# A change to a kernel

A Trainium2 kernel in Tile for eight cores. Each change is traced through the code before it is run; then its result is given, and at the end why.

## The inputs

From the reference program:

~~~python
kernel_name = 'mk_seq_postln_d1_jaxref_r8_f66fdf'
~~~

The reference program's inputs, by name, type and shape, before any split over the cores:

~~~text
L0_attn_x: bfloat16 [1, 2048, 128]
L0_attn_Wq: bfloat16 [128, 128]
L0_attn_bq: bfloat16 [128]
L0_attn_Wk: bfloat16 [128, 128]
L0_attn_bk: bfloat16 [128]
L0_attn_Wv: bfloat16 [128, 128]
L0_attn_bv: bfloat16 [128]
L0_attn_Wo: bfloat16 [128, 128]
L0_attn_bo: bfloat16 [128]
L0_ffn_router_w: bfloat16 [8, 128]
L0_ffn_expert_gate: bfloat16 [8, 128, 256]
L0_ffn_expert_up: bfloat16 [8, 128, 256]
L0_ffn_expert_down: bfloat16 [8, 256, 128]
L0_ffn_shared_gate: bfloat16 [128, 256]
L0_ffn_shared_up: bfloat16 [128, 256]
L0_ffn_shared_down: bfloat16 [256, 128]
~~~

## The kernel

This version passes the check below. Lines that stand in the diff are not repeated here, as marked.

~~~python
from concourse import mybir, bass
import contextlib
BF = mybir.dt.bfloat16
F32 = mybir.dt.float32
ACTF = mybir.ActivationFunctionType
OP = mybir.AluOpType
AX = mybir.AxisListType
PSUM = bass.MemoryType.PSUM
ET = mybir.EngineType
def input_shard_spec():
    return {}
def kernel(tc, ins, outs):
    nc = tc.nc
    x = ins["L0_attn_x"][0]
    out = outs[0][0]
# ... lines 16 to 28 stand in the diff
        ident = cst.tile([128, 128], BF, name="ident")
        nc.gpsimd.affine_select(out=ident[:], in_=ones[:], pattern=[[-1, 128]], compare_op=OP.is_equal,
                                fill=0.0, base=0, channel_multiplier=1)
        hm16 = cst.tile([128, 16], F32, name="hm16")
        nc.gpsimd.memset(hm16[:], 1.0)
        nc.gpsimd.affine_select(out=hm16[:], in_=hm16[:], pattern=[[-8, 16]], compare_op=OP.is_ge,
                                fill=0.0, base=0, channel_multiplier=1)
        nc.gpsimd.affine_select(out=hm16[:], in_=hm16[:], pattern=[[8, 16]], compare_op=OP.is_ge,
                                fill=0.0, base=7, channel_multiplier=-1)
        cm = cst.tile([128, 4, 128], BF, name="cm")
        nc.gpsimd.memset(cm[:], 0.0)
        nc.gpsimd.affine_select(out=cm[:], in_=cm[:], pattern=[[0, 4], [1, 128]], compare_op=OP.is_ge,
                                fill=-1.0e38, base=0, channel_multiplier=-1)
        xd = cst.tile([128, 9, 128], BF, name="xd")
        xs = cst.tile([128, 8, 128], BF, name="xs")
        wraw = cst.tile([128, 4, 128], BF, name="wraw")
        bcol = cst.tile([128, 4], BF, name="bcol")
        with tc.manual_schedule(engines={ET.SP, ET.Activation}):
            nc.scalar.dma_start(out=wraw[:, 0, :], in_=ins["L0_attn_Wq"][:, :])
            nc.scalar.dma_start(out=wraw[:, 1, :], in_=ins["L0_attn_Wk"][:, :])
            nc.scalar.dma_start(out=bcol[:, 0:1], in_=ins["L0_attn_bq"].rearrange("(p o) -> p o", o=1))
            nc.scalar.dma_start(out=bcol[:, 1:2], in_=ins["L0_attn_bk"].rearrange("(p o) -> p o", o=1))
# ... lines 51 to 62 stand in the diff
            nc.sync.dma_start(out=bor[:], in_=ins["L0_attn_bo"].rearrange("(o f) -> o f", o=1))
            nc.sync.dma_start(out=bcol[:, 2:3], in_=ins["L0_attn_bv"].rearrange("(p o) -> p o", o=1))
            nc.sync.dma_start(out=bcol[:, 3:4], in_=ins["L0_attn_bo"].rearrange("(p o) -> p o", o=1))
            GU = cst.tile([128, 9, 512], BF, name="GU")
            DN = cst.tile([128, 9, 2, 128], BF, name="DN")
            nc.sync.dma_start(out=GU[:, 0:8, 0:256], in_=ins["L0_ffn_expert_gate"].rearrange("e d f -> d e f"))
            nc.sync.dma_start(out=GU[:, 0:8, 256:512], in_=ins["L0_ffn_expert_up"].rearrange("e d f -> d e f"))
            nc.sync.dma_start(out=GU[:, 8, 0:256], in_=ins["L0_ffn_shared_gate"][:, :])
            nc.sync.dma_start(out=GU[:, 8, 256:512], in_=ins["L0_ffn_shared_up"][:, :])
            nc.sync.dma_start(out=DN[:, 0:8], in_=ins["L0_ffn_expert_down"].rearrange("e (p t) d -> p e t d", t=2))
            nc.sync.dma_start(out=DN[:, 8], in_=ins["L0_ffn_shared_down"].rearrange("(p t) d -> p t d", t=2))
        with tc.manual_schedule(engines={ET.PE, ET.Activation, ET.DVE, ET.Pool}):
            strip = cst.tile([128, 17], F32, name="strip")
            nc.vector.memset(strip[:, 0:8], 1.0)
# ... lines 77 to 89 stand in the diff
            nc.gpsimd.memset(mhalf[:], -0.5)
            iota8 = cst.tile([128, 8], F32, name="iota8")
            nc.gpsimd.iota(iota8[:], [[1, 8]], base=0, channel_multiplier=0, allow_small_or_imprecise_dtypes=True)
            nc.gpsimd.memset(vs[:, :, :, 8:9], 1.0)
            nc.gpsimd.tensor_copy(out=va[:, :, :, 8], in_=am[:].unsqueeze(2).broadcast_to([128, 9, 16]))
# ... lines 95 to 132 stand in the diff
                for i, s_ in enumerate(srcs):
                    nc.tensor.matmul(p[:, i].rearrange("p h d -> p (h d)"), s_, wT[:, 2, :], start=True, stop=True)
                for dst, m in outs_:
                    if m is None:
                        nc.vector.tensor_copy(out=dst, in_=p[:])
# ... lines 138 to 152 stand in the diff
                make_v([xdT[:, 0, :]], [(va[:, 0:1, :, 0:8], None)])
            def v_b():
                make_v([xdT[:, 8, :]], [(va[:, 8:9, :, 9:17], None)])
# ... lines 156 to 168 stand in the diff
            R1 = cst.tile([128, 136], BF, name="R1")
            R2 = cst.tile([128, 136], BF, name="R2")
            R4 = cst.tile([128, 8], BF, name="R4")
            R5 = cst.tile([1, 2, 136], BF, name="R5")
            def hilo(src, hi, lo, tmpname):
# ... lines 174 to 179 stand in the diff
                nc.vector.tensor_copy(out=wof[:], in_=pw[:])
                sm = cst.tile([128, 1], F32, name="wosum")
                nc.vector.tensor_reduce(out=sm[:], in_=wof[:], axis=AX.X, op=OP.add)
                nc.vector.tensor_scalar(out=sm[:], in0=sm[:], scalar1=1.0 / 128.0, scalar2=None, op0=OP.mult)
                nc.vector.tensor_scalar(out=wof[:], in0=wof[:], scalar1=sm[:, 0:1], scalar2=None, op0=OP.subtract)
                hilo(wof[:], R1[:, 0:128], R2[:, 0:128], "wo")
            rc = cst.tile([8, 128], F32, name="rc")
            rch = cst.tile([8, 2, 128], BF, name="rch")
            def prep_r1():
                sm = cst.tile([8, 1], F32, name="rsum")
                nc.vector.tensor_reduce(out=sm[:], in_=rw[:], axis=AX.X, op=OP.add)
                nc.vector.tensor_scalar(out=sm[:], in0=sm[:], scalar1=1.0 / 128.0, scalar2=None, op0=OP.mult)
                nc.vector.tensor_scalar(out=rc[:], in0=rw[:], scalar1=sm[:, 0:1], scalar2=None, op0=OP.subtract)
                hilo(rc[:], rch[:, 0, :], rch[:, 1, :], "r")
                sb = cst.tile([1, 1], F32, name="bsum")
                nc.vector.tensor_reduce(out=sb[:], in_=bor[:], axis=AX.X, op=OP.add)
                nc.vector.tensor_scalar(out=sb[:], in0=sb[:], scalar1=1.0 / 128.0, scalar2=None, op0=OP.mult)
                bf = cst.tile([1, 128], F32, name="bof")
                nc.vector.tensor_scalar(out=bf[:], in0=bor[:], scalar1=sb[:, 0:1], scalar2=None, op0=OP.subtract)
                hilo(bf[:], R5[:, 0, 0:128], R5[:, 1, 0:128], "b")
            def prep_r2():
                pr = ps_m.tile([128, 2, 8], BF, name="pr", tag="m")
                for i in range(2):
                    nc.tensor.transpose(out=pr[:, i, :], in_=rch[:, i, :], identity=ident[0:8, 0:8])
                nc.vector.tensor_copy(out=R3[:, 128:136], in_=pr[:, 0, :])
                nc.vector.tensor_copy(out=R4[:], in_=pr[:, 1, :])
            def prep_r3():
                pw = ps_m.tile([128, 16], F32, name="pwr", tag="m")
                nc.tensor.matmul(pw[:, 0:8], wraw[:, 3, :], R3[:, 128:136], start=True, stop=False)
                nc.tensor.matmul(pw[:, 0:8], wraw[:, 3, :], R4[:], start=False, stop=True)
                pb = ps_m.tile([1, 8], F32, name="pbr", tag="m")
                nc.tensor.matmul(pb[:], bcol[:, 3:4], R3[:, 128:136], start=True, stop=False)
                nc.tensor.matmul(pb[:], bcol[:, 3:4], R4[:], start=False, stop=True)
                wr = cst.tile([128, 8], F32, name="wr")
                nc.vector.tensor_copy(out=wr[:], in_=pw[:, 0:8])
                hilo(wr[:], R1[:, 128:136], R2[:, 128:136], "wr")
# ... lines 216 to 441 stand in the diff
            (recv,) = cc.sems
            cc.remote_dma_broadcast_einops(every[:].rearrange("p r a f -> p r (a f)"), ysend[:].rearrange("p a f -> p (a f)"),
                                           remote_sem=recv, repeat="R p f -> S p R f")
            cc.wait_inc(recv, 16, acquire=[every[:]])
        ov = out.rearrange("(n p) f -> p n f", p=128)
        nc.sync.dma_start(out=ov[:, 8:16, :], in_=every[:, :, 1, :])
        for r in range(8):
            eng = nc.scalar if r % 2 else nc.sync
            eng.dma_start(out=ov[:, 7 - r, :], in_=every[:, r, 0, :])
~~~

## The check

Each version is built for the chip and then run in the instruction-level simulator with its race detector on. The run must end, and the outputs must be finite and agree with the reference within bounds. A version can fail by a data race, a semaphore race, a deadlock, NaN or inf, wrong values, a read of memory that it has not written, or a refusal by the build. The simulator fills memory that was never written with NaN and refuses most reads of bytes that still belong to an earlier tile. Tile gives a tile its slot at its first write; tiles of one tag take their slots in the order in which the code first writes them, while other ready work may be reordered; a deadlock over slots is found when the kernel is built.

## Change 1, to the kernel above

~~~diff
--- before.py
+++ after.py
@@ -16,13 +16,14 @@
     SC = 1.0 / (8.0 ** 0.5)
     pid = nc.sync.partition_id()
     pidv = nc.vector.partition_id()
+    pidt = nc.tensor.partition_id()
     es = contextlib.ExitStack()
     with es:
         cst = es.enter_context(tc.tile_pool(name="cst", bufs=1))
         wk = es.enter_context(tc.tile_pool(name="wk", bufs=2))
         pp = es.enter_context(tc.tile_pool(name="pp", bufs=4))
         ps_s = es.enter_context(tc.tile_pool(name="ps_s", bufs=2, space=PSUM))
-        ps_m = es.enter_context(tc.tile_pool(name="ps_m", bufs=2, space=PSUM))
+        ps_m = es.enter_context(tc.tile_pool(name="ps_m", bufs=3, space=PSUM))
         ps_a = es.enter_context(tc.tile_pool(name="ps_a", bufs=1, space=PSUM))
         ones = cst.tile([128, 128], BF, name="ones")
         nc.gpsimd.memset(ones[:], 1.0)
@@ -51,12 +52,12 @@
             nc.scalar.dma_start(out=wraw[:, 2, :], in_=ins["L0_attn_Wv"][:, :])
             nc.sync.dma_start(out=xd[:, 0, :], in_=x[bass.ds((7 - pid) * 128, 128), :])
             nc.sync.dma_start(out=xd[:, 8, :], in_=x[bass.ds((8 + pid) * 128, 128), :])
+            nc.scalar.dma_start(out=wraw[:, 3, :], in_=ins["L0_attn_Wo"][:, :])
             nc.scalar.dma_start(out=xs[:], in_=x[0:1024, :].rearrange("(p j) f -> p j f", p=128))
             for s in range(1, 8):
                 off = ((s - 1) + ((s + pid) // 8) * (1 + pid)) * 128
                 off = nc.sync.snap(off, min_val=0, max_val=1920)
                 nc.sync.dma_start(out=xd[:, s, :], in_=x[bass.ds(off, 128), :])
-            nc.sync.dma_start(out=wraw[:, 3, :], in_=ins["L0_attn_Wo"][:, :])
             rw = cst.tile([8, 128], BF, name="rw")
             nc.sync.dma_start(out=rw[:], in_=ins["L0_ffn_router_w"][:, :])
             bor = cst.tile([1, 128], BF, name="bor")
@@ -77,13 +78,15 @@
             nc.vector.memset(strip[:, 8:17], 0.0)
             am = cst.tile([128, 9], F32, name="am")
             bm = cst.tile([128, 9], F32, name="bm")
-            hm = cst.tile([128, 4], F32, name="hm")
             va = cst.tile([128, 9, 16, 18], BF, name="va")
             vs = cst.tile([128, 8, 16, 9], BF, name="vs")
-            bcf = cst.tile([128, 2], F32, name="bcf")
+            bcf = cst.tile([128, 3], F32, name="bcf")
+            dum = cst.tile([128, 512], BF, name="dum")
+            nc.vector.memset(dum[:], 0.0)
             nc.vector.tensor_copy(out=am[:], in_=strip[:, bass.ds(pidv, 9)])
             nc.vector.tensor_scalar(out=bm[:], in0=am[:], scalar1=-1.0, scalar2=1.0, op0=OP.mult, op1=OP.add)
-            nc.vector.tensor_reduce(out=hm[:], in_=hm16[:].rearrange("p (g h) -> p h g", g=4), axis=AX.X, op=OP.add)
+            hmx = cst.tile([128, 16, 128], BF, name="hmx")
+            nc.vector.tensor_copy(out=hmx[:], in_=hm16[:].unsqueeze(2).broadcast_to([128, 16, 128]))
             warm = cst.tile([128, 1], F32, name="warm")
             nc.scalar.activation(out=warm[:], in_=hm16[:, 0:1], func=ACTF.Exp)
             mhalf = cst.tile([128, 1], F32, name="mhalf")
@@ -95,38 +98,41 @@
             nc.gpsimd.tensor_copy(out=va[:, :, :, 17], in_=bm[:].unsqueeze(2).broadcast_to([128, 9, 16]))
             R3 = cst.tile([128, 136], BF, name="R3")
             nc.gpsimd.tensor_scalar(out=R3[:, 0:128], in0=ident[:], scalar1=-1.0 / 128.0, scalar2=1.0, op0=OP.add, op1=OP.mult)
+            id4 = cst.tile([128, 128, 4], BF, name="id4")
+            nc.gpsimd.tensor_copy(out=id4[:], in_=ident[:].unsqueeze(2).broadcast_to([128, 128, 4]))
             wT = cst.tile([128, 3, 128], BF, name="wT")
             xdT = cst.tile([128, 9, 128], BF, name="xdT")
             xsT = cst.tile([128, 8, 128], BF, name="xsT")
             kts = cst.tile([128, 8, 128], BF, name="kts")
-            ktA = cst.tile([128, 9, 128], BF, name="ktA")
-            ktB = cst.tile([128, 9, 128], BF, name="ktB")
-            bdq = cst.tile([128, 2, 4, 128], BF, name="bdq")
+            ktd = cst.tile([128, 9, 128], BF, name="ktd")
+            bdq = cst.tile([128, 2, 16, 128], BF, name="bdq")
+            qb = cst.tile([128, 2, 128], BF, name="qb")
+            sels = {s_: nc.tensor.snap((s_ + pidt) // 8, min_val=0, max_val=1) for s_ in range(1, 8)}
+            def dummy(n, w=512):
+                for _ in range(n):
+                    pz = ps_m.tile([128, 512], F32, name="pz", tag="m")
+                    nc.tensor.matmul(pz[:, 0:w], dum[:, 0:128], dum[:, 0:w], start=True, stop=True)
             def transposes(dst, srcs):
                 n = len(srcs)
                 pt = ps_m.tile([128, n, 128], BF, name="pt", tag="m")
                 for i, s_ in enumerate(srcs):
                     nc.tensor.transpose(out=pt[:, i, :], in_=s_, identity=ident[:])
                 nc.vector.tensor_copy(out=dst, in_=pt[:])
-            def make_q(which, slot):
+            def q_proj(which, slot):
                 p = ps_m.tile([128, 128], F32, name="pq", tag="m")
                 nc.tensor.matmul(p[:], wT[:, 0, :], xdT[:, slot, :], start=True, stop=True)
-                nc.vector.scalar_tensor_tensor(out=bdq[:, which], in0=p[:].unsqueeze(1).broadcast_to([128, 4, 128]),
-                                               scalar=bcf[:, 0:1], in1=hm[:].unsqueeze(2).broadcast_to([128, 4, 128]),
-                                               op0=OP.add, op1=OP.mult)
+                nc.vector.tensor_scalar(out=qb[:, which, :], in0=p[:], scalar1=bcf[:, 0:1], scalar2=None, op0=OP.add)
+            def q_bd(which, lo, hi):
+                nc.vector.tensor_tensor(out=bdq[:, which, lo:hi, :], in0=qb[:, which, :].unsqueeze(1).broadcast_to([128, hi - lo, 128]),
+                                        in1=hmx[:, lo:hi, :], op=OP.mult)
             def make_k1(slot, dst):
                 p = ps_m.tile([128, 128], F32, name="pk1", tag="m")
                 nc.tensor.matmul(p[:], wT[:, 1, :], xdT[:, slot, :], start=True, stop=True)
                 nc.scalar.activation(out=dst, in_=p[:], func=ACTF.Identity, bias=bcf[:, 1:2])
-            def make_k(src, n, outs_):
+            def make_k(src, n, dst):
                 p = ps_m.tile([128, n, 128], F32, name="pk", tag="m")
                 nc.tensor.matmul(p[:].rearrange("p n t -> p (n t)"), wT[:, 1, :], src.rearrange("p n t -> p (n t)"), start=True, stop=True)
-                for dst, m in outs_:
-                    if m is None:
-                        nc.vector.tensor_scalar(out=dst, in0=p[:], scalar1=bcf[:, 1:2], scalar2=None, op0=OP.add)
-                    else:
-                        nc.vector.scalar_tensor_tensor(out=dst, in0=p[:], scalar=bcf[:, 1:2],
-                                                       in1=m.unsqueeze(2).broadcast_to([128, n, 128]), op0=OP.add, op1=OP.mult)
+                nc.vector.tensor_scalar(out=dst, in0=p[:], scalar1=bcf[:, 1:2], scalar2=None, op0=OP.add)
             def make_v(srcs, outs_):
                 n = len(srcs)
                 p = ps_m.tile([128, n, 16, 8], F32, name="pv", tag="m")
@@ -138,15 +144,22 @@
                     else:
                         nc.vector.tensor_tensor(out=dst, in0=p[:], in1=m.unsqueeze(2).unsqueeze(3).broadcast_to([128, n, 16, 8]), op=OP.mult)
             def head():
+                dummy(6)
                 transposes(wT[:, 0:2, :], [wraw[:, 0, :], wraw[:, 1, :]])
-                nc.vector.tensor_copy(out=bcf[:], in_=bcol[:, 0:2])
+                nc.vector.tensor_copy(out=bcf[:, 0:2], in_=bcol[:, 0:2])
                 transposes(xdT[:, 0:1, :], [xd[:, 0, :]])
-                make_q(0, 0)
-                make_k1(0, ktA[:, 0, :])
+                q_proj(0, 0)
+                make_k1(0, ktd[:, 0, :])
+                q_bd(0, 0, 4)
+                q_bd(0, 4, 8)
             def head_b():
+                q_bd(0, 8, 16)
                 transposes(xdT[:, 8:9, :], [xd[:, 8, :]])
-                make_q(1, 8)
-                make_k1(8, ktB[:, 8, :])
+                q_proj(1, 8)
+                make_k1(8, ktd[:, 8, :])
+                q_bd(1, 0, 8)
+            def bd2():
+                q_bd(1, 8, 16)
             def wv():
                 transposes(wT[:, 2:3, :], [wraw[:, 2, :]])
             def v_a():
@@ -156,13 +169,13 @@
             def st_t(lo, hi):
                 return lambda: transposes(xsT[:, lo:hi, :], [xs[:, s, :] for s in range(lo, hi)])
             def st_k(lo, hi):
-                return lambda: make_k(xsT[:, lo:hi, :], hi - lo, [(kts[:, lo:hi, :], None)])
+                return lambda: make_k(xsT[:, lo:hi, :], hi - lo, kts[:, lo:hi, :])
             def st_v(lo, hi):
                 return lambda: make_v([xsT[:, s, :] for s in range(lo, hi)], [(vs[:, lo:hi, :, 0:8], None)])
             def mx_t(lo, hi):
                 return lambda: transposes(xdT[:, lo:hi, :], [xd[:, s, :] for s in range(lo, hi)])
             def mx_k(lo, hi):
-                return lambda: make_k(xdT[:, lo:hi, :], hi - lo, [(ktA[:, lo:hi, :], am[:, lo:hi]), (ktB[:, lo:hi, :], bm[:, lo:hi])])
+                return lambda: make_k(xdT[:, lo:hi, :], hi - lo, ktd[:, lo:hi, :])
             def mx_v(lo, hi):
                 return lambda: make_v([xdT[:, s, :] for s in range(lo, hi)],
                                       [(va[:, lo:hi, :, 0:8], am[:, lo:hi]), (va[:, lo:hi, :, 9:17], bm[:, lo:hi])])
@@ -174,6 +187,7 @@
                 nc.vector.tensor_copy(out=hi, in_=src)
                 nc.vector.tensor_tensor(out=lo, in0=src, in1=hi, op=OP.subtract)
             def prep_wo():
+                nc.vector.tensor_copy(out=bcf[:, 2:3], in_=bcol[:, 2:3])
                 pw = ps_m.tile([128, 128], BF, name="pw", tag="m")
                 nc.tensor.transpose(out=pw[:], in_=wraw[:, 3, :], identity=ident[:])
                 wof = cst.tile([128, 128], F32, name="wof")
@@ -216,226 +230,265 @@
                 br = cst.tile([1, 8], F32, name="br")
                 nc.vector.tensor_copy(out=br[:], in_=pb[:])
                 hilo(br[:], R5[:, 0, 128:136], R5[:, 1, 128:136], "br")
-            accM = ps_a.tile([128, 16, 18], F32, name="accM")
-            accB = ps_a.tile([128, 16, 9], F32, name="accB")
+            acc = ps_a.tile([128, 16, 18], F32, name="acc")
             ysend = cst.tile([128, 2, 128], BF, name="ysend")
             units = []
-            def add_slot(qk, vaug, acc, first=False, last=False, diag=False):
+            def add_slot(qs, kt, vaug, cols, first=False, last=False, diag=False):
                 for u in range(2):
-                    units.append((qk, vaug, acc, first, last, diag, u))
-            add_slot([(0, ktA[:, 0, :])], va[:, 0, :, 0:9], accM[:, :, 0:9], first=True, diag=True)
-            add_slot([(1, ktB[:, 8, :])], va[:, 8, :, 9:18], accB, first=True, diag=True)
-            for s in (0, 1):
-                add_slot([(1, kts[:, s, :])], vs[:, s], accB)
+                    units.append((qs, kt, vaug, cols, first, last, diag, u))
+            add_slot(0, ktd[:, 0, :], va[:, 0, :, 0:9], slice(0, 9), first=True, diag=True)
+            add_slot(1, ktd[:, 8, :], va[:, 8, :, 9:18], slice(9, 18), diag=True)
             for s in range(1, 8):
-                add_slot([(0, ktA[:, s, :]), (1, ktB[:, s, :])], va[:, s], accM, last=(s == 7))
-            for s in range(2, 8):
-                add_slot([(1, kts[:, s, :])], vs[:, s], accB, last=(s == 7))
+                add_slot(bass.ds(sels[s], 1), ktd[:, s, :], va[:, s], slice(0, 18))
+            for s in range(8):
+                add_slot(1, kts[:, s, :], vs[:, s], slice(9, 18), last=(s == 7))
             NU = len(units)
             sps, pts = {}, {}
             def QK(i):
-                qk, vaug, acc, first, last, diag, u = units[i]
+                qs, kt, vaug, cols, first, last, diag, u = units[i]
                 sp = ps_s.tile([128, 2, 512], F32, name="sp", tag="s")
                 sps[i] = sp
                 if diag:
                     for gg in range(2):
                         nc.tensor.matmul(sp[:, gg, :], ident[:], cm[:].rearrange("p h q -> p (h q)"), start=True, stop=False,
                                          skip_group_check=True)
-                for k, (wq, kt) in enumerate(qk):
-                    for gg in range(2):
-                        g = 2 * u + gg
-                        r = slice(32 * g, 32 * g + 32)
-                        nc.tensor.matmul(sp[:, gg, :], kt[r, :], bdq[r, wq].rearrange("p h q -> p (h q)"),
-                                         start=(k == 0 and not diag), stop=(k == len(qk) - 1), skip_group_check=True)
+                for gg in range(2):
+                    h0 = 8 * u + 4 * gg
+                    if isinstance(qs, int):
+                        rhs = bdq[:, qs, h0:h0 + 4, :].rearrange("p h q -> p (h q)")
+                    else:
+                        rhs = bdq[:, qs, h0:h0 + 4, :].rearrange("p o h q -> p (o h q)")
+                    nc.tensor.matmul(sp[:, gg, :], kt, rhs, start=not diag, stop=True, skip_group_check=True)
             def EXP(i):
                 pt = pp.tile([128, 8, 128], BF, name="pt_", tag="p")
                 pts[i] = pt
                 nc.scalar.activation(out=pt[:].rearrange("p h q -> p (h q)"), in_=sps.pop(i)[:].rearrange("p g c -> p (g c)"),
                                      func=ACTF.Exp, scale=SC)
             def PV(i):
-                qk, vaug, acc, first, last, diag, u = units[i]
+                qs, kt, vaug, cols, first, last, diag, u = units[i]
                 pt = pts.pop(i)
                 for h in range(8):
                     H = 8 * u + h
-                    nc.tensor.matmul(acc[:, H, :], pt[:, h, :], vaug[:, H, :],
+                    nc.tensor.matmul(acc[:, H, cols], pt[:, h, :], vaug[:, H, :],
                                      start=(first and H == 0), stop=(last and H == 15), skip_group_check=True)
-            def tail(which, fin):
-                T = {}
+            class Tail:
+                pass
+            def mk_tail(which):
+                T = Tail()
                 slot_x = 0 if which == 0 else 8
-                def small(name, w=1):
-                    return wk.tile([128, w], F32, name=name)
-                def rstd(src_var, nm):
+                last = which == 1
+                def small(name, w=1, dt=F32):
+                    return wk.tile([128, w], dt, name=name)
+                def rstd(var, nm):
                     ve = small("ve" + nm)
-                    nc.gpsimd.tensor_scalar(out=ve[:], in0=src_var, scalar1=1e-5, scalar2=1.0, op0=OP.add, op1=OP.mult)
+                    nc.vector.tensor_scalar(out=ve[:], in0=var, scalar1=1e-5, scalar2=None, op0=OP.add)
                     rs = small("rs" + nm)
                     nc.gpsimd.tensor_tensor(out=rs[:], in0=ve[:], in1=mhalf[:], op=OP.pow)
                     return rs
-                def t0():
-                    num = T["num"] = fin()
+                def norm():
+                    num = acc[:, :, 9 * which:9 * which + 9]
                     rin = small("rin", 16)
                     nc.vector.reciprocal(out=rin[:], in_=num[:, :, 8])
-                    at = T["at"] = wk.tile([128, 16, 8], BF, name="at")
-                    nc.vector.tensor_tensor(out=at[:], in0=num[:, :, 0:8], in1=rin[:].unsqueeze(2).broadcast_to([128, 16, 8]), op=OP.mult)
-                def t1():
+                    T.at = wk.tile([128, 16, 8], BF, name="at")
+                    nc.vector.tensor_tensor(out=T.at[:], in0=num[:, :, 0:8], in1=rin[:].unsqueeze(2).broadcast_to([128, 16, 8]), op=OP.mult)
+                def att_t():
                     pT = ps_m.tile([128, 128], BF, name="pT", tag="m")
-                    nc.tensor.transpose(out=pT[:], in_=T["at"][:].rearrange("p h d -> p (h d)"), identity=ident[:])
-                    atT = T["atT"] = wk.tile([128, 128], BF, name="atT")
-                    nc.vector.tensor_scalar(out=atT[:], in0=pT[:], scalar1=bcol_f[:, 0:1], scalar2=None, op0=OP.add)
-                def t2():
-                    py = T["py"] = ps_m.tile([128, 136], F32, name="py", tag="m")
-                    nc.tensor.matmul(py[:], xdT[:, slot_x, :], R3[:], start=True, stop=False, skip_group_check=True)
-                    nc.tensor.matmul(py[:, 128:136], xdT[:, slot_x, :], R4[:], start=False, stop=False, skip_group_check=True)
+                    nc.tensor.transpose(out=pT[:], in_=T.at[:].rearrange("p h d -> p (h d)"), identity=ident[:])
+                    T.atT = wk.tile([128, 128], BF, name="atT")
+                    nc.vector.tensor_scalar(out=T.atT[:], in0=pT[:], scalar1=bcf[:, 2:3], scalar2=None, op0=OP.add)
+                def pre():
+                    T.py = ps_m.tile([128, 136], F32, name="py", tag="m")
+                    nc.tensor.matmul(T.py[:], xdT[:, slot_x, :], R3[:], start=True, stop=False, skip_group_check=True)
+                    nc.tensor.matmul(T.py[:, 128:136], xdT[:, slot_x, :], R4[:], start=False, stop=False, skip_group_check=True)
                     for i in range(2):
-                        nc.tensor.matmul(py[:], ones[0:1, :], R5[:, i, :], start=False, stop=False, skip_group_check=True)
-                    nc.tensor.matmul(py[:], T["atT"][:], R1[:], start=False, stop=False, skip_group_check=True)
-                    nc.tensor.matmul(py[:], T["atT"][:], R2[:], start=False, stop=True, skip_group_check=True)
-                    mx = T["mx"] = small("mx", 8)
-                    nc.vector.max(out=mx[:], in_=py[:, 128:136])
+                        nc.tensor.matmul(T.py[:], ones[0:1, :], R5[:, i, :], start=False, stop=False, skip_group_check=True)
+                def proj():
+                    nc.tensor.matmul(T.py[:], T.atT[:], R1[:], start=False, stop=False, skip_group_check=True)
+                    nc.tensor.matmul(T.py[:], T.atT[:], R2[:], start=False, stop=True, skip_group_check=True)
+                def yb():
+                    T.yb = wk.tile([128, 128], BF, name="yb")
+                    if last:
+                        nc.scalar.copy(out=T.yb[:], in_=T.py[:, 0:128])
+                    else:
+                        nc.vector.tensor_copy(out=T.yb[:], in_=T.py[:, 0:128])
+                def route():
+                    T.mx = small("mx", 8)
+                    nc.vector.max(out=T.mx[:], in_=T.py[:, 128:136])
                     ix = wk.tile([128, 8], mybir.dt.uint32, name="ix")
-                    nc.vector.max_index(out=ix[:], in_max=mx[:], in_values=py[:, 128:136])
-                    yb = T["yb"] = wk.tile([128, 128], BF, name="yb")
-                    nc.vector.tensor_copy(out=yb[:], in_=py[:, 0:128])
-                    ixf = small("ixf")
-                    nc.vector.tensor_copy(out=ixf[:], in_=ix[:, 0:1])
-                    oh = small("oh", 8)
-                    nc.vector.tensor_scalar(out=oh[:], in0=iota8[:], scalar1=ixf[:, 0:1], scalar2=None, op0=OP.is_equal)
-                    D1 = T["D1"] = wk.tile([128, 8, 128], BF, name="D1")
-                    for e in range(8):
-                        nc.vector.tensor_scalar(out=D1[:, e, :], in0=ident[:], scalar1=oh[:, e:e + 1], scalar2=None, op0=OP.mult)
+                    nc.vector.max_index(out=ix[:], in_max=T.mx[:], in_values=T.py[:, 128:136])
+                    oh = small("oh", 8, BF)
+                    nc.vector.tensor_tensor(out=oh[:], in0=iota8[:], in1=ix[:, 0:1].broadcast_to([128, 8]), op=OP.is_equal)
+                    T.D1 = wk.tile([128, 2, 128, 4], BF, name="D1")
+                    for hf in range(2):
+                        nc.vector.tensor_tensor(out=T.D1[:, hf], in0=id4[:], in1=oh[:, 4 * hf:4 * hf + 4].unsqueeze(1).broadcast_to([128, 128, 4]),
+                                                op=OP.mult)
+                def ln1():
                     st = small("st1", 6)
-                    nc.vector.bn_stats(out=st[:], in_=py[:, 0:128])
+                    nc.vector.bn_stats(out=st[:], in_=T.py[:, 0:128])
                     mv = small("mv1", 2)
                     nc.vector.bn_aggr(out=mv[:], in_=st[:])
-                    rs = T["rs"] = rstd(mv[:, 1:2], "1")
-                def t2b():
-                    rs = T["rs"]
-                    x1 = T["x1"] = wk.tile([128, 128], F32, name="x1")
-                    nc.vector.tensor_scalar(out=x1[:], in0=T["py"][:, 0:128], scalar1=rs[:, 0:1], scalar2=None, op0=OP.mult)
-                    c = T["c"] = small("c", 4)
-                    nc.vector.tensor_scalar(out=c[:, 0:1], in0=rs[:], scalar1=0.5, scalar2=None, op0=OP.mult)
-                    nc.vector.tensor_tensor(out=c[:, 1:2], in0=c[:, 0:1], in1=rs[:], op=OP.mult)
-                    th = small("th")
-                    nc.scalar.activation(out=th[:], in_=T["mx"][:, 0:1], func=ACTF.Tanh, scale=c[:, 0:1])
-                    sg = small("sg")
-                    nc.vector.tensor_scalar(out=sg[:], in0=th[:], scalar1=0.5, scalar2=0.5, op0=OP.mult, op1=OP.add)
-                    nc.vector.tensor_tensor(out=c[:, 2:3], in0=c[:, 0:1], in1=sg[:], op=OP.mult)
-                    nc.vector.scalar_tensor_tensor(out=c[:, 3:4], in0=c[:, 2:3], scalar=2.0, in1=c[:, 2:3], op0=OP.mult, op1=OP.mult)
-                def t3(hf):
+                    T.rs = rstd(mv[:, 1:2], "1")
+                def ln1b():
+                    c = T.c = small("c", 6)
+                    nc.vector.tensor_scalar(out=c[:, 0:1], in0=T.rs[:], scalar1=0.5, scalar2=None, op0=OP.mult)
+                    T.x1 = wk.tile([128, 128], F32, name="x1")
+                    if not last:
+                        nc.vector.tensor_tensor(out=c[:, 1:2], in0=c[:, 0:1], in1=T.rs[:], op=OP.mult)
+                    nc.vector.tensor_scalar(out=T.x1[:], in0=T.py[:, 0:128], scalar1=T.rs[:, 0:1], scalar2=None, op0=OP.mult)
+                def score():
+                    T.th = small("th")
+                    nc.scalar.activation(out=T.th[:], in_=T.mx[:, 0:1], func=ACTF.Tanh, scale=T.c[:, 0:1])
+                def score_b():
+                    c = T.c
+                    if last:
+                        nc.vector.scalar_tensor_tensor(out=c[:, 5:6], in0=T.th[:], scalar=1.0, in1=c[:, 0:1], op0=OP.add, op1=OP.mult)
+                    else:
+                        nc.vector.scalar_tensor_tensor(out=c[:, 5:6], in0=T.th[:], scalar=1.0, in1=c[:, 0:1], op0=OP.add, op1=OP.mult)
+                        nc.vector.tensor_scalar(out=c[:, 2:3], in0=c[:, 5:6], scalar1=0.5, scalar2=None, op0=OP.mult)
+                        nc.vector.tensor_tensor(out=c[:, 3:4], in0=c[:, 2:3], in1=c[:, 5:6], op=OP.mult)
+                def disp():
+                    T.xeT = wk.tile([128, 8, 128], BF, name="xeT")
+                    pe = ps_m.tile([128, 8, 128], BF, name="pe", tag="m")
+                    for hf in range(2):
+                        for e in range(4):
+                            nc.tensor.transpose(out=pe[:, 4 * hf + e, :], in_=T.yb[:], identity=T.D1[:, hf, :, e])
+                        eng = nc.scalar.copy if (last and hf == 0) else nc.vector.tensor_copy
+                        eng(out=T.xeT[:, 4 * hf:4 * hf + 4, :], in_=pe[:, 4 * hf:4 * hf + 4, :])
+                def y_t():
+                    pe = ps_m.tile([128, 128], BF, name="pes", tag="m")
+                    nc.tensor.transpose(out=pe[:], in_=T.yb[:], identity=ident[:])
+                    T.yT = wk.tile([128, 128], BF, name="yT")
+                    eng = nc.scalar.copy if last else nc.vector.tensor_copy
+                    eng(out=T.yT[:], in_=pe[:])
+                    T.hb = wk.tile([128, 2, 256], BF, name="hb")
+                T.pg = [None, None]
+                def gu_alloc():
+                    if last:
+                        t = ps_s.tile([128, 2, 512], F32, name="sp", tag="s")
+                        T.pg = [t[:, 0, :], t[:, 1, :]]
+                def gu_s():
+                    if not last:
+                        T.pg[0] = ps_m.tile([128, 512], F32, name="pg", tag="m")[:]
+                    nc.tensor.matmul(T.pg[0], T.yT[:], GU[:, 8, :], start=True, stop=True)
+                def gu_e(lo, hi):
+                    def f():
+                        if lo == 0 and not last:
+                            T.pg[1] = ps_m.tile([128, 512], F32, name="pg", tag="m")[:]
+                        for e in range(lo, hi):
+                            nc.tensor.matmul(T.pg[1], T.xeT[:, e, :], GU[:, e, :], start=(e == 0), stop=(e == 7))
+                    return f
+                def glu(k):
+                    def f():
+                        c, pg = T.c, T.pg[k]
+                        if last:
+                            sc = T.rs[:, 0:1] if k == 0 else c[:, 5:6]
+                            tg = wk.tile([128, 256], F32, name="tg")
+                            nc.scalar.activation(out=tg[:], in_=pg[:, 0:256], func=ACTF.Silu, scale=sc)
+                            nc.vector.scalar_tensor_tensor(out=T.hb[:, k, :], in0=tg[:], scalar=sc, in1=pg[:, 256:512], op0=OP.mult, op1=OP.mult)
+                        else:
+                            tg = wk.tile([128, 256], F32, name="tg")
+                            nc.scalar.activation(out=tg[:], in_=pg[:, 0:256], func=ACTF.Tanh, scale=c[:, 2 * k:2 * k + 1])
+                            a1 = wk.tile([128, 256], F32, name="a1")
+                            nc.vector.scalar_tensor_tensor(out=a1[:], in0=tg[:], scalar=1.0, in1=pg[:, 0:256], op0=OP.add, op1=OP.mult)
+                            nc.vector.scalar_tensor_tensor(out=T.hb[:, k, :], in0=a1[:], scalar=c[:, 2 * k + 1:2 * k + 2], in1=pg[:, 256:512],
+                                                           op0=OP.mult, op1=OP.mult)
+                    return f
+                def h_t(k):
+                    def f():
+                        if k == 0:
+                            T.hT = wk.tile([128, 2, 2, 128], BF, name="hT")
+                        ph = ps_m.tile([128, 2, 128], BF, name="ph", tag="m")
+                        hbv = T.hb[:].rearrange("p k (f t) -> p k t f", t=2)
+                        for t in range(2):
+                            nc.tensor.transpose(out=ph[:, t, :], in_=hbv[:, k, t, :], identity=ident[:])
+                        nc.vector.tensor_copy(out=T.hT[:, k], in_=ph[:])
+                    return f
+                def down(hf):
                     def f():
                         if hf == 0:
-                            T["xeT"] = wk.tile([128, 8, 128], BF, name="xeT")
-                        xeT, D1 = T["xeT"], T["D1"]
-                        pe = ps_m.tile([128, 512], F32, name="pe", tag="m")
-                        nc.tensor.matmul(pe[:], T["yb"][:], D1[:, 4 * hf:4 * hf + 4, :].rearrange("p e t -> p (e t)"), start=True, stop=True)
-                        nc.vector.tensor_copy(out=xeT[:, 4 * hf:4 * hf + 4, :].rearrange("p e t -> p (e t)"), in_=pe[:])
+                            T.eo = wk.tile([128, 8, 128], BF, name="eo")
+                            if last:
+                                T.pd = ps_s.tile([128, 2, 512], F32, name="sp", tag="s")
+                        if last:
+                            pd = T.pd[:, hf, :].rearrange("p (e d) -> p e d", e=4)
+                        else:
+                            pd = ps_m.tile([128, 4, 128], F32, name="pd", tag="m")[:]
+                        for t in range(2):
+                            nc.tensor.matmul(pd, T.hT[:, 1, t, :], DN[:, 4 * hf:4 * hf + 4, t, :], start=(t == 0), stop=(t == 1))
+                        eng = nc.scalar.copy if (last and hf == 0) else nc.vector.tensor_copy
+                        eng(out=T.eo[:, 4 * hf:4 * hf + 4, :], in_=pd)
                     return f
-                def t3s():
-                    pe = ps_m.tile([128, 128], BF, name="pes", tag="m")
-                    nc.tensor.transpose(out=pe[:], in_=T["yb"][:], identity=ident[:])
-                    T["yT"] = wk.tile([128, 128], BF, name="yT")
-                    nc.vector.tensor_copy(out=T["yT"][:], in_=pe[:])
-                def t4(k):
+                def pf_a():
+                    T.pf = ps_m.tile([128, 128], F32, name="pf", tag="m")
+                    for t in range(2):
+                        nc.tensor.matmul(T.pf[:], T.hT[:, 0, t, :], DN[:, 8, t, :], start=(t == 0), stop=False)
+                def pf_b(hf):
                     def f():
-                        if k == 0:
-                            T["hb"] = wk.tile([128, 2, 256], BF, name="hb")
-                        pg = ps_m.tile([128, 512], F32, name="pg", tag="m")
-                        if k == 0:
-                            nc.tensor.matmul(pg[:], T["yT"][:], GU[:, 8, :], start=True, stop=True)
-                        else:
-                            for e in range(8):
-                                nc.tensor.matmul(pg[:], T["xeT"][:, e, :], GU[:, e, :], start=(e == 0), stop=(e == 7))
-                        c = T["c"]
-                        tg = wk.tile([128, 256], F32, name="tg")
-                        nc.scalar.activation(out=tg[:], in_=pg[:, 0:256], func=ACTF.Tanh, scale=c[:, 2 * k:2 * k + 1])
-                        a1 = wk.tile([128, 256], F32, name="a1")
-                        nc.vector.scalar_tensor_tensor(out=a1[:], in0=tg[:], scalar=1.0, in1=pg[:, 0:256], op0=OP.add, op1=OP.mult)
-                        nc.vector.scalar_tensor_tensor(out=T["hb"][:, k, :], in0=a1[:], scalar=c[:, 2 * k + 1:2 * k + 2], in1=pg[:, 256:512],
-                                                       op0=OP.mult, op1=OP.mult)
+                        for e in range(4):
+                            nc.tensor.matmul(T.pf[:], T.D1[:, hf, :, e], T.eo[:, 4 * hf + e, :], start=False, stop=(hf == 1 and e == 3))
                     return f
-                def t5():
-                    ph = ps_m.tile([128, 2, 2, 128], BF, name="ph", tag="m")
-                    hbv = T["hb"][:].rearrange("p k (f t) -> p k t f", t=2)
-                    for k in range(2):
-                        for t in range(2):
-                            nc.tensor.transpose(out=ph[:, k, t, :], in_=hbv[:, k, t, :], identity=ident[:])
-                    T["hT"] = wk.tile([128, 2, 2, 128], BF, name="hT")
-                    nc.vector.tensor_copy(out=T["hT"][:], in_=ph[:])
-                    T["eo"] = wk.tile([128, 8, 128], BF, name="eo")
-                def t6(hf):
-                    def f():
-                        pd = ps_m.tile([128, 4, 128], F32, name="pd", tag="m")
-                        for t in range(2):
-                            nc.tensor.matmul(pd[:], T["hT"][:, 1, t, :], DN[:, 4 * hf:4 * hf + 4, t, :], start=(t == 0), stop=(t == 1))
-                        nc.vector.tensor_copy(out=T["eo"][:, 4 * hf:4 * hf + 4, :], in_=pd[:])
-                    return f
-                def t7():
-                    pf = T["pf"] = ps_m.tile([128, 128], F32, name="pf", tag="m")
-                    for t in range(2):
-                        nc.tensor.matmul(pf[:], T["hT"][:, 0, t, :], DN[:, 8, t, :], start=(t == 0), stop=False)
-                    for e in range(8):
-                        nc.tensor.matmul(pf[:], T["D1"][:, e, :], T["eo"][:, e, :], start=False, stop=(e == 7))
-                    z = wk.tile([128, 128], F32, name="z")
-                    nc.vector.tensor_tensor(out=z[:], in0=pf[:], in1=T["x1"][:], op=OP.add)
+                def ln2():
+                    z = T.z = wk.tile([128, 128], F32, name="z")
+                    nc.vector.tensor_tensor(out=z[:], in0=T.pf[:], in1=T.x1[:], op=OP.add)
                     st = small("st2", 6)
                     nc.vector.bn_stats(out=st[:], in_=z[:])
-                    mv = small("mv2", 2)
-                    nc.vector.bn_aggr(out=mv[:], in_=st[:])
-                    rs2 = rstd(mv[:, 1:2], "2")
-                    T["z"], T["mv2"], T["rs2"] = z, mv, rs2
-                def t8():
-                    nc.vector.tensor_scalar(out=ysend[:, which, :], in0=T["z"][:], scalar1=T["mv2"][:, 0:1], scalar2=T["rs2"][:, 0:1],
+                    T.mv2 = small("mv2", 2)
+                    nc.vector.bn_aggr(out=T.mv2[:], in_=st[:])
+                    T.rs2 = rstd(T.mv2[:, 1:2], "2")
+                def fin():
+                    nc.vector.tensor_scalar(out=ysend[:, which, :], in0=T.z[:], scalar1=T.mv2[:, 0:1], scalar2=T.rs2[:, 0:1],
                                             op0=OP.subtract, op1=OP.mult)
-                return [t0, t1, t2, t2b, t3(0), t3(1), t3s, t4(0), t4(1), t5, t6(0), t6(1), t7, t8]
-            bcol_f = cst.tile([128, 1], F32, name="bcol_f")
-            numA = cst.tile([128, 16, 9], F32, name="numA")
-            numB1 = cst.tile([128, 16, 9], F32, name="numB1")
-            numB = cst.tile([128, 16, 9], F32, name="numB")
-            def finA():
-                nc.vector.tensor_copy(out=bcol_f[:], in_=bcol[:, 2:3])
-                nc.vector.tensor_copy(out=numA[:], in_=accM[:, :, 0:9])
-                nc.vector.tensor_copy(out=numB1[:], in_=accM[:, :, 9:18])
-                return numA
-            def finB():
-                nc.vector.tensor_tensor(out=numB[:], in0=accB[:], in1=numB1[:], op=OP.add)
-                return numB
+                for k, v in list(locals().items()):
+                    if callable(v) and k != "T":
+                        setattr(T, "f_" + k, v)
+                return T
             fill = {i: [] for i in range(NU + 2)}
             fill[0] = [head_b, wv, v_a]
-            fill[1] = [st_t(0, 2), v_b]
-            fill[2] = [st_k(0, 2)]
-            fill[3] = [st_v(0, 2), mx_t(1, 4)]
-            fill[4] = [mx_k(1, 4)]
-            fill[5] = [mx_v(1, 4)]
-            fill[6] = [mx_t(4, 8)]
-            fill[7] = [mx_k(4, 8)]
-            fill[9] = [mx_v(4, 8)]
-            fill[11] = [st_t(2, 5)]
-            fill[12] = [st_k(2, 5)]
-            fill[13] = [st_v(2, 5)]
-            fill[14] = [st_t(5, 8)]
-            fill[15] = [st_k(5, 8)]
-            fill[16] = [st_v(5, 8)]
-            fill[17] = [prep_wo, prep_r1]
-            fill[18] = [prep_r2]
-            fill[20] = [prep_r3]
-            ta = tail(0, finA)
-            at_unit = 23
-            for k, stp in enumerate(ta[:-2]):
-                fill[min(at_unit + k, NU - 1)].append(stp)
-            late = ta[-2:]
+            fill[1] = [bd2, v_b, mx_t(1, 4)]
+            fill[2] = [mx_k(1, 4)]
+            fill[3] = [mx_v(1, 4)]
+            fill[5] = [mx_t(4, 8)]
+            fill[6] = [mx_k(4, 8)]
+            fill[7] = [mx_v(4, 8)]
+            fill[9] = [st_t(0, 4)]
+            fill[10] = [st_k(0, 4)]
+            fill[11] = [st_v(0, 4)]
+            fill[12] = [st_t(4, 8)]
+            fill[13] = [st_k(4, 8)]
+            fill[14] = [st_v(4, 8)]
+            fill[15] = [prep_wo, prep_r1]
+            fill[16] = [prep_r2]
+            fill[17] = [prep_r3]
+            TA, TB = mk_tail(0), mk_tail(1)
+            fill[18] = [TA.f_norm]
+            fill[19] = [TA.f_att_t, TA.f_pre]
+            fill[20] = [TA.f_proj, TA.f_yb, TA.f_route, TA.f_ln1]
+            fill[22] = [TA.f_ln1b, TA.f_y_t, TA.f_disp]
+            fill[24] = [TA.f_score, TA.f_score_b, TA.f_gu_s, TA.f_gu_e(0, 4)]
+            fill[25] = [TA.f_gu_e(4, 8)]
+            fill[26] = [TA.f_glu(0)]
+            fill[27] = [TA.f_glu(1)]
+            fill[28] = [TA.f_h_t(0)]
+            fill[29] = [TA.f_h_t(1)]
+            fill[30] = [TA.f_down(0)]
+            fill[31] = [TA.f_down(1), TA.f_pf_a]
+            fill[32] = [TA.f_pf_b(0), TA.f_pf_b(1), TA.f_ln2, TA.f_fin]
             head()
             QK(0)
             for i in range(NU):
                 EXP(i)
                 if i + 1 < NU:
                     QK(i + 1)
+                if i >= 1:
+                    PV(i - 1)
                 for f in fill[i]:
                     f()
-                if i >= 1:
-                    PV(i - 1)
+            TB.f_pre()
+            nc.scalar.activation(out=warm[:], in_=hm16[:, 0:1], func=ACTF.Silu)
             PV(NU - 1)
-            for f in late:
-                f()
-            for f in tail(1, finB):
+            for f in [TB.f_norm, TB.f_att_t, TB.f_proj, TB.f_yb, TB.f_route, TB.f_y_t, TB.f_ln1, TB.f_gu_alloc, TB.f_disp, TB.f_gu_s, TB.f_ln1b,
+                      TB.f_gu_e(0, 8), TB.f_score, TB.f_score_b, TB.f_glu(0), TB.f_glu(1), TB.f_h_t(0), TB.f_h_t(1), TB.f_down(0), TB.f_down(1),
+                      TB.f_pf_a, TB.f_pf_b(0), TB.f_pf_b(1), TB.f_ln2, TB.f_fin]:
                 f()
         every = cst.tile([128, 8, 2, 128], BF, name="every")
         with tc.collective(replica_groups=[list(range(8))], shared_outs=[every[:]], sems=1) as cc:
~~~

### Trace

1. Hunks, in order.
 - Pools: adds `pidt`; `ps_m` goes from 2 to 3 buffers.
 - DMA: the load of `wraw[:, 3, :]` moves from `nc.sync` to `nc.scalar`.
 - Constants: `hm` goes; `bcf` gets 3 columns; `dum` [128,512] and `hmx` [128,16,128] are new.
 - Projections: `id4`, `ktd`, `qb`, `sels` and `dummy` are new; `bdq` becomes [128,2,16,128]; `make_q` splits into `q_proj` and `q_bd`.
 - `head`, `head_b` and new `bd2` fill parts of `bdq`.
 - `mx_k` writes unmasked `ktd`; `prep_wo` writes `bcf[:, 2:3]`.
 - Attention: `accM` and `accB` become one `acc`; the unit list, QK, PV, tail, `fill` table and main loop are rewritten, with PV now ahead of the fills.

2. PSUM space. `sp` [128,2,512] F32 is 4 KiB, two banks, times 2 buffers: 4 banks. The largest tile of tag "m" is 2 KiB (`pz`, `pg`, and `pe` [128,8,128] BF): one bank times 3. `acc` holds 16*18*4 = 1152 bytes: one bank. 4 + 3 + 1 = 8 banks, exactly the eight that exist.

3. Moved DMA. `wraw[:, 3, :]` has the same source and destination as before, only another issuing queue. Its readers `prep_wo` and `prep_r3` are traced far later, and Tile derives their wait from the tile access.

4. Head mask. `hm16[p,h]` is 1 for 8h <= p <= 8h+7. `hmx` copies it over 128 columns in BF, and 0 and 1 are exact there. `bdq[:, w, h, :] = qb * hmx[:, h]` keeps only head h's eight partitions, so contraction over all 128 partitions with `kt` gives head h's scores. The index `h0 = 8 * u + 4 * gg` puts heads 8u..8u+7 into `sp`, matching `H = 8 * u + h` in PV. The arithmetic is sound once every part of `bdq` is filled.

5. Is the dynamic query choice consistent with the masks? `am[j] = strip[pid + j]` is 1 while pid + j < 8. `sels[s] = (s + pidt) // 8` is 0 in the same case. At pid 3, s = 4 gives 0 with am 1; s = 5 gives 1 with bm 1. At pid 7, s = 7 the value is 1, within `max_val=1`. The other column half of `va[:, s]` is zero, so it adds nothing. `bdq[:, qs, h0:h0 + 4, :]` is [128,1,4,128], and o, h, q flatten to 512 columns.

6. Who writes each part of `bdq` before its first read? The only writers printed are in `q_bd`.
 - `head()` ends with `q_bd(0, 0, 4)` and `q_bd(0, 4, 8)`, so query 0 has heads 0..7 filled.
 - `QK(0)`: unit 0 is `(0, ktd[:, 0, :], ..., u=0)`; h0 is 0 and 4; it reads heads 0..7. All are written.
 - Loop i = 0: `EXP(0)`, then `if i + 1 < NU: QK(i + 1)`, that is `QK(1)`. Unit 1 has qs = 0 and u = 1, because `add_slot` appends u = 0 and 1 for the same slot. h0 = 8 + 4*gg is 8, then 12. The operands are `bdq[:, 0, 8:12, :]` and `bdq[:, 0, 12:16, :]`.
 - Only after this call does `for f in fill[i]: f()` run `fill[0] = [head_b, wv, v_a]`, and `head_b` begins with `q_bd(0, 8, 16)`.

7. Can anything repair that order? Tile tracks dependencies as instructions are traced. At the trace of `QK(1)` there is no earlier write of heads 8..15, so no read-after-write edge can exist. The later `q_bd(0, 8, 16)` becomes a write-after-read successor and must wait for those matmuls. The enclosing `manual_schedule` names PE and DVE. No memset of `bdq` is printed, and the gaps in the listing coincide with the diff's hunks. The removed `make_q` wrote all of `bdq[:, which]` in one instruction inside `head`, which is why the same loop order had worked. Bytes at query 0, heads 8..15 are thus read before any write, on every core. `bdq` sits in `cst` with bufs=1 and its slot was taken at `q_bd(0, 0, 4)`, so the read has a valid address and unwritten contents. The fill is NaN.

8. The same question for later trips. `QK(2)` at i = 1 reads query 1 heads 0..7, written by `q_bd(1, 0, 8)` in fill 0: in time. `QK(3)` at i = 2 reads heads 8..15 of query 1, written by `bd2` in fill 1: in time. `QK(4)` at i = 3 reads `ktd[:, 1]`, written by `mx_k(1, 4)` in fill 2: in time. `QK(10)` at i = 9 reads `ktd[:, 4]`, from fill 6: in time. `QK(18)` at i = 17 reads `kts[:, 0]`, from fill 10. Unit 33, the last, reads `kts[:, 7]`, from fill 13. So a QK at trip i needs its producer in fill i-1 or earlier; heads 8..15 of query 0 alone miss that.

9. `acc` bits. Only unit 0, H = 0 has start set; it clears the bank's bits, as the Trainium skill's PSUM page says of `first_mm`. Units 2 and 3 write columns 9..17 with clear bits and overwrite. This shared-bank idiom with disjoint columns is the one that page allows. `TA.f_norm` runs at fill 18 after `PV(17)`, the last unit to write columns 0..8; the same page permits a synchronised read of an open group, and Tile orders DVE against the PE writes of that bank.

10. Slots of tag "m". In tail A `py` lives from fill 19 to `ln1b` in fill 22, beside one or two short tiles. The two `pg` tiles span 24 to 27 with no other "m" tile. `pf` spans 31 to 32. In tail B `py`, `pes` and `pe` fit three slots, since `pT` is freed by `atT`. Unread `pz` tiles are successive PE writes. No cycle over slots is found.

11. Operands. GpSimd's new `id4` copy stays in SBUF. `bcf[:, 2:3]` is written in fill 15 and read in fill 19. `D1[:, hf, :, e]` is a stepped view in SBUF, with partitions from dim 0.

12. Weighing. The read in `QK(1)` is fixed by program order, holds on every schedule, and precedes both tails and nearly all attention work. Any NaN in the results would come after it, so the earlier event is the unwritten read. The label could fall on the NaN instead, if only the filled value is noticed. The forecast is a failure at `QK(1)`, on `bdq[:, 0, 8:16, :]`, as a read of never-written memory.

Verdict before the run: it reads memory that it has not written, or goes out of bounds (chance of passing: 3 in 100).

### Result

The version read memory that it had not written, or went out of bounds.

~~~text
concourse.bass_interp.WorkerFailure: Worker process crashed during simulation: 1 (exit code 1), 2 (exit code 1), 3 (exit code 1), 4 (exit code 1), 5 (exit code 1), 6 (exit code 1), 7 (exit code 1), 8 (exit code 1)
Worker 1 raised RuntimeError: Attempt to read data for sbuf tensor bdq_202 (id: 36) accessed memory that's uninitialized
(The other workers' errors are in this exception's `raised`, and on stderr.)
~~~

## Trying a fix

Steps 6 and 7 found this fault: the message's uninitialized `bdq_202` is their `bdq`, read by `QK(1)` at query 0, heads 8..15. A repair must trace `q_bd(0, 8, 16)` before that call; `head()` already traces its two siblings there.

~~~diff
--- before.py
+++ after.py
@@ -153,6 +153,6 @@
                 q_bd(0, 0, 4)
                 q_bd(0, 4, 8)
+                q_bd(0, 8, 16)
             def head_b():
-                q_bd(0, 8, 16)
                 transposes(xdT[:, 8:9, :], [xd[:, 8, :]])
                 q_proj(1, 8)
~~~

`head()` now writes all sixteen heads of query 0 before `QK(0)` and `QK(1)`, so Tile can make the matmuls wait for the writes. No tile, byte or PSUM bank is added. The remaining risk is what the early stop hid: the masked `D1` operands given to `transpose`, the dynamic `bdq` index, and the numerics of the new tail. By the trace these hold, so a pass is likely. Chance of passing: 87 in 100.

The patched version passed the check.

The pass confirms that the late write of query 0's heads 8..15 was the fault, and the patch cures it by order alone. It gives up only the placement of `q_bd(0, 8, 16)` behind `QK(1)` in the traced order. Another place would be `fill[0]` run ahead of `QK(i + 1)`, which moves far more. The trace had checked the dynamic index and the form of the `D1` view, but not the numerics of the new tail or of the masked transposes; for those the evidence is this pass. The patched version was not run on a chip, and no other hunk was tested alone.

## Why change 1 failed

The deciding rule is that a read must follow the write of its bytes in the code, because a dependency can only reach back to a write already traced. It comes from the code's order and the message. Before the change, `make_q` wrote all heads of a query in one instruction inside `head()`. A chip would be harmed too (not run): by the same code order the matmuls would take whatever bytes SBUF held as the queries of those heads.

The trace in hindsight. Steps 6 and 7 decided it, and their reading of the order holds.

Step 8's count holds: slots 0, 8, 1..7 and eight `kts` slots make 17 slots and 34 units, so unit 33 is the last, and `fill[13] = [st_k(4, 8)]` writes the `kts[:, 7]` that it reads. Unit 32, issued at trip 31, reads `kts[:, 7]` before it and is in time as well.

Step 7's absence of a memset on `bdq` rests on printed lines, since every gap in the listing is a hunk of the diff; the message agrees with it. The pass of the patched version leaves steps 2, 9 and 10 without a failure in the simulator.

To carry over. When a change splits one full-buffer write into pieces spread over a software-pipelined loop, check each piece against the earliest prefetched reader: here `QK(i + 1)` runs before `fill[i]`, so its operands must be written by `fill[i - 1]` or earlier, or in code before the loop, such as `head()`.
